# A change to a kernel

A Trainium2 kernel in raw Bass. Each change is traced through the code before it is run; then its result is given, and at the end why.

## The inputs

The reference program's inputs, by name, type and shape:

~~~text
L0_attn_hidden_states: float32 [1, 1024, 512]
L0_attn_up_w: float32 [128, 512]
L0_attn_gate_w: float32 [128, 512]
L0_attn_local_point: float32 [128]
L0_attn_local_approx_output: float32 [512, 128]
L0_attn_fuse_weight: float32 [512, 128, 6]
L0_attn_discount_factor: float32 [6]
L0_attn_ffn_gate_w: float32 [1248, 512]
L0_attn_ffn_up_w: float32 [1248, 512]
L0_attn_ffn_down_w: float32 [512, 1248]
L0_ffn_router_w: float32 [8, 512]
L0_ffn_router_b: float32 [8]
L0_ffn_A: float32 [8, 16, 512]
L0_ffn_Bm: float32 [8, 512, 16]
L1_attn_Wq: float32 [512, 512]
L1_attn_bq: float32 [512]
L1_attn_Wk: float32 [512, 512]
L1_attn_bk: float32 [512]
L1_attn_Wv: float32 [512, 512]
L1_attn_bv: float32 [512]
L1_attn_Wo: float32 [512, 512]
L1_attn_bo: float32 [512]
L1_ffn_base_W: float32 [512, 512]
L1_ffn_base_b: float32 [512]
L1_ffn_router_W: float32 [15, 512]
L1_ffn_router_b: float32 [15]
L1_ffn_A: float32 [8, 16, 512]
L1_ffn_B: float32 [8, 512, 16]
L1_ffn_expert_map: int32 [15]
~~~

## The kernel

This version passes the check below. Parts that the changes do not touch are left out, as marked.

~~~python
from contextlib import ExitStack
import numpy as np
import concourse.bass as bass
from concourse import mybir
F32 = mybir.dt.float32
F32R = mybir.dt.float32r
BF16 = mybir.dt.bfloat16
I32 = mybir.dt.int32
ALU = mybir.AluOpType
ACT = mybir.ActivationFunctionType
AX = mybir.AxisListType
P = 128
TOK, D = 1024, 512
KD = D // P
NT = TOK // P
HALF = TOK // 2
HT = HALF // P
FF = 1248
FC = -(-FF // P)
FSHORT = FF - (FC - 1) * P
ORDERS = 6
ORDER_MIN = 4
DELTA_MAX = 2.5
NE = 8
RANK = 16
SCALE0 = 8.0 / RANK
SCALE1 = 32.0 / 16.0
ROUTES = 2 * NE - 1
ROUTES_PAD = 16
HEADS, HD = 32, 16
GH = 4
GROUPS = HEADS // GH
QK_ROWS = 3 * HD
SIDE = 64
ST_ROWS = QK_ROWS + 2
DEN_COLS = GH * HALF // P
STACKS = 4
HEAD_ORDER = (0, 2, 1, 3)
EPS = 1e-5
MASKED = -1.0e30
SLOT = 1024
RESIDENT = ["lora_a", "lora_b"]
# ... lines 43 to 45 left out
RES_AT = {name: n for n, name in enumerate(RESIDENT)}
def weight_items():
    items, arrays = [], []
    def add(dest, name):
        if name not in arrays:
            arrays.append(name)
        items.append((dest, name))
    for half in range(2):
# ... lines 54 to 70 left out
ITEMS, ARRAYS = weight_items()
def lay_out_weights(w):
    def kxm(a):
        t = a.T
        return t.reshape(t.shape[0] // P, P, t.shape[1]).transpose(1, 0, 2)
# ... lines 76 to 79 left out
    at = {name: n for n, name in enumerate(ARRAYS)}
    def put(name, n, a):
        if a.ndim == 3:
            a = a.reshape(P, -1)
        out[at[name], :a.shape[0], n:n + a.shape[1]] = a
    def pair(name, left, right):
        v = out[at[name]].reshape(P, KD, 2, P)
        v[:, :, 0, :left.shape[2]] = left
        v[:, :, 1, :right.shape[2]] = right
# ... lines 89 to 122 left out
VEC_POINT, VEC_ROUTER0, VEC_ROUTER1, VEC_Q, VEC_K, VEC_V = 0, 1, 2, 3, 3 + KD, 3 + 2 * KD
VECS = VEC_V + KD
QSTEPS = [(0, j) for j in range(HT)] + [(1, j) for j in (0, 5, 1, 6, 2, 7, 3, 4)]
STEPS = len(QSTEPS)
DIAGONAL = [s for s, (half, j) in enumerate(QSTEPS) if j >= HT * half]
LAG = 2
NPROB = GH * (LAG + 1)
# ... lines 130 to 136 left out
MAX_UNITS = max_units()
UNITS = len(MAX_UNITS)
UNIT_COST = 128
MAX_START = 4
MAX_END = 3
VECTOR_COLUMNS = 400
SPLIT_AT = {(0, 0): "wo0", (0, 1): "wo1"}
INVERT_AT = (HT + LAG + 2, LAG + 3)
DIVIDE_AT = {(g, s): (g // 2 - 1, half) for g in range(2, GROUPS, 2) for half, s in ((0, 1), (1, 9))}
DIVIDE_AT[GROUPS - 1, STEPS - 2] = (KD - 1, 0)
OUT_PARTS = [(t, k) for t in range(HT) for k in range(KD - 1)]
OUT_AT = {}
for _n, (_t, _k) in enumerate(OUT_PARTS):
    OUT_AT.setdefault((GROUPS - 2, MAX_END + 3 + _n // 2), []).append((_t, _k))
    OUT_AT.setdefault((GROUPS - 1, 2 + _n * (STEPS - 2) // len(OUT_PARTS)), []).append((HT + _t, _k))
X_AFTER = (3, 4)
def step_width(s):
    half, j = QSTEPS[s]
    return HALF - max(0, P * j - HALF * half)
def per_bank(s):
    return 2 if step_width(s) <= 2 * P else 1
def score_bank(s, place):
    hh = HEAD_ORDER[place]
    return (place, 0) if per_bank(s) == 1 else (hh // 2, hh % 2)
def banks_before(g, s):
    per_group = [GH // per_bank(n) for n in range(STEPS)]
    return g * sum(per_group) + sum(per_group[:s])
RING = 3
WIDE_RING = RING + 2
WIDE_FROM = banks_before(GROUPS - 2, MAX_END + 1)
assert WIDE_FROM % RING == 0
def score_place(b):
    return b % RING if b < WIDE_FROM else (b - WIDE_FROM) % WIDE_RING
# ... lines 170 to 189 left out
MAX_PLAN = max_plan()
def extras(g, s, hh):
    todo = list(MAX_PLAN.get((g, s, hh), []))
    if 1 <= g < GROUPS - 1 and (s, hh) == (MAX_END + 2, 0):
        todo.append(("m", g + 1, 0))
    if hh == GH - 1:
        todo += [("o", t, k) for t, k in OUT_AT.get((g, s), [])]
    return todo
def psum_users():
    users = [("x", 0), ("x", 1)]
    for half in range(2):
        users += [("s", half), ("f", half * FC), ("l", half)]
        for c in range(1, FC):
            users.append(("f", half * FC + c))
            if c in X_AFTER:
                users.append(("x", 2 + 2 * half + X_AFTER.index(c)))
    users += [("r", 0)] + [(which, m) for m in range(2) for which in ("q", "k")]
    users += [("a", 0), ("w", 0)]
    for g in range(2):
        users += [("max", UNITS * g + u) for u in range(UNITS)] + [("q", 2 + g), ("m", g), ("k", 2 + g)]
    users += [(kind, k) for g in range(GROUPS) for s in range(STEPS) for hh in range(GH)
              for kind, k, part in extras(g, s, hh) if kind != "o" or part == 0]
    users = [(user, (2 * (n % 2), 2 * (n % 2) + 1)) for n, user in enumerate(users)]
    return users + [(("last", n), (2 * n, 2 * n + 1)) for n in range(2)]
USERS = psum_users()
USER_AT = {u: n for n, (u, _) in enumerate(USERS)}
def build(nc, stream, router1, x_in, vec, bias_rows, discount, expert_map, heads_dram, den_dram, out):
    nodes = ExitStack()
    with nodes:
        def sem(name):
            return nodes.enter_context(nc.semaphore(name))
        def sb(stack, name, shape, dt=F32):
            return stack.enter_context(nc.sbuf_tensor(name, shape, dt))
        ident = sb(nodes, "ident", [P, P])
# ... lines 224 to 235 left out
        vec_sb = sb(nodes, "vec_sb", [P, VECS])
# ... lines 237 to 272 left out
        block1 = ExitStack()
# ... lines 274 to 276 left out
        attn_hi = sb(block1, "attn_hi", [P, KD, TOK], F32R)
        attn_lo = sb(block1, "attn_lo", [P, KD, TOK], F32R)
        v_sb = sb(block1, "v_sb", [P, NT, HEADS // 2, 3 * HD])
        probs = sb(block1, "probs", [P, NPROB, HALF])
        u_sb = sb(block1, "u_sb", [P, 2, HALF])
        hw1 = [sb(block1, f"hw1_{n}", [P, TOK], F32R) for n in ("hi", "lo")]
        den = sb(block1, "den", [P, 2, DEN_COLS])
        u_all, den_all = stage[:, 0, :], stage[:, 1, :]
        maxcol = sb(block1, "maxcol", [P, 2, GH, NT])
        maxrest = sb(block1, "maxrest", [P, 2, GH, NT // 2])
        negm = sb(block1, "negm", [GH * NT, 2, 2, P], F32R)
# ... lines 288 to 295 left out
        slot = [nodes.enter_context(nc.psum_tensor(f"slot{n}", [P, 2, 512], F32)) for n in range(2)]
        bank = [nodes.enter_context(nc.psum_tensor(f"bank{n}", [P, 512], F32)) for n in range(4)]
        S = {name: sem(name) for name in (
# ... lines 299 to 307 left out
            "max_ready max_free max_joined m_ready m_free "
            "q_stored k_stored stacks0 stacks1 stacks2 stacks3 negm_landed0 negm_landed1 "
            "st_ready exp_done masked pv_done u_free u_landed0 u_landed1 "
            "den_landed0 den_landed1 den_inverted den_stored den_spread0 den_spread1 last_den last_f last_hi last_lo "
            "attn_f attn_hi_ready attn_lo_ready y_biased y_added o_ready o_free last_ready out_sb_ready stored dve k_ones blank "
        ).split()}
        def queries(g):
            if g % STACKS == STACKS - 1:
                return xt_hi[:, KD - 2:, :]
            return qst[:, g % STACKS]
        def keys(g):
            if g % STACKS == STACKS - 1:
                return xt_lo[:, KD - 2:, :]
            return kst[:, g % STACKS]
        def head_rows(hh, rows):
            side = hh // 2
            return slice(SIDE * side, SIDE * side + rows)
        def wide(ap, *dims):
            return bass.AP(ap.tensor, ap.offset, [ap.ap[0], *[list(d) for d in dims]])
        def slot_of(user):
            return slot[USERS[USER_AT[user]][1][0] // 2]
        def bank_of(user):
            n = USERS[USER_AT[user]][1][0]
            return slot[n // 2][:, n % 2, :]
        def freed(user):
            n = USER_AT[user]
            waits = []
            for b in USERS[n][1]:
                before = [u for u, at in USERS[:n] if b in at]
                if before:
                    kind, k = before[-1]
                    waits.append((S["t_lo"], 7 * k + 1) if kind == "s" else (S[f"{kind}_free"], k + 1))
            return waits[:1] if len(set(str(w) for w in waits)) == 1 else waits
        def h_done(k):
            half, c = k // FC, k % FC
            return (S["out_ready"], HT * (half + 1)) if c == FC - 1 else (S["h_used"], (FC - 1) * half + c + 1)
        def x_bank(q, n):
            return slot_of(("x", q))[:, n, :] if q < 6 else bank[2 * (q - 6) + n][:, :]
        def o_bank(t):
            return slot_of(("last", t // 2))[:, t % 2, :] if t < 4 else bank[t - 4][:, :]
        def score_ps(b):
            n = score_place(b)
            return bank[n][:, :] if n < RING else slot[n - RING][:, 1, :]
        def wait_slot(pe, user):
            for f in freed(user):
                pe.wait_ge(*f)
        item_at, ring_at = {}, {}
# ... lines 355 to 358 left out
        def ring_of(name, half=0):
            n = item_at[(name, half)]
            r = ring_at[n] % 2
            return n, ring_hi[:, r, :], ring_lo[:, r, :]
# ... lines 363 to 384 left out
        def res(name):
            return res_hi[:, RES_AT[name], :], res_lo[:, RES_AT[name], :]
# ... lines 387 to 389 left out
        def natural(which, m, part):
            if m % 2:
                return (attn_hi, attn_lo)[part][:, 2 + "qk".index(which), :]
            return (qst, kst)["qk".index(which)][:, 2, part, :]
        block = nodes.enter_context(nc.Block())
        @block.sync
        def _(sp):
            def weights(n):
                if n >= 2:
                    sp.wait_ge(S["w_lo"], n - 1)
                sp.dma_start(stage[:, n % 2, :], stream[ARRAYS.index(ITEMS[n][1])]).then_inc(S[f"w_landed{n % 2}"], 16)
# ... lines 401 to 441 left out
            def neg_max(g):
                sp.wait_ge(S["m_free"], g + 1)
                for side in range(2):
                    for part in range(2):
                        row = queries(g)[SIDE * side + QK_ROWS + part:SIDE * side + QK_ROWS + part + 1].bitcast(F32)
                        columns = negm[2 * NT * side:2 * NT * (side + 1), g % 2, part, :].bitcast(F32)
                        sp.dma_start(row.rearrange("p b (i n) -> p (b i) n", n=P), columns
                                     ).then_inc(S[f"negm_landed{g % 2}"], 16)
            def gather(g, half):
                e = 2 * g + half
                columns = slice(half * HALF, (half + 1) * HALF)
                rows = [HD * (GH * (g % 2) + hh) for hh in range(GH)]
                u_at = [32 * hh + HD * (hh % 2) for hh in range(GH)]
                den_at = [32 * hh + HD * ((hh + 1) % 2) for hh in range(GH)]
                sp.wait_ge(S["u_free"], e + 1)
                if e == 0:
                    sp.wait_ge(S["w_lo"], len(ITEMS))
                if g % 2 == 0 and g > 0:
                    sp.wait_ge(S["attn_lo_ready"], 2 * (g // 2 - 1) + half + 1)
                for hh in range(GH):
                    if e == 2 * GROUPS - 1:
                        sp.dma_start(den_all[rows[hh]:rows[hh] + HD, columns], u_sb[den_at[hh]:den_at[hh] + HD, half, :]
                                     ).then_inc(S["last_den"], 16)
                    else:
                        sp.dma_start(den[P // GH * hh:P // GH * (hh + 1), half, :],
                                     u_sb[den_at[hh]:den_at[hh] + 1, half, :].rearrange("p (c n) -> p c n", n=DEN_COLS)
                                     ).then_inc(S[f"den_landed{half}"], 16)
                if e == 2 * GROUPS - 1:
                    return
                for hh in range(GH):
                    sp.dma_start(u_all[rows[hh]:rows[hh] + HD, columns], u_sb[u_at[hh]:u_at[hh] + HD, half, :]
                                 ).then_inc(S[f"u_landed{half}"], 16)
            def spread_den(g, half):
                e = 2 * g + half
                sp.wait_ge(S["den_inverted"], e + 1)
                sp.dma_start(den_dram[e].rearrange("h (c n) -> (h c) n", n=DEN_COLS), den[:, half, :]
                             ).then_inc(S["den_stored"], 16)
                sp.wait_ge(S["den_stored"], 16 * (e + 1))
                to = (slice(GH * HD * (g % 2), GH * HD * (g % 2 + 1)), slice(half * HALF, (half + 1) * HALF))
                sp.dma_start(den_all[to], bass.AP(den_dram.tensor, den_dram[e, 0].offset,
                                                  [[HALF, GH], [0, HD], [1, HALF]])
                             ).then_inc(S[f"den_spread{half}"], 16)
            store("q", 0)
            store("k", 0)
# ... lines 486 to 501 left out
            for g in range(GROUPS):
                for s in range(STEPS):
# ... lines 504 to 508 left out
                        neg_max(g + 1)
                    if s == INVERT_AT[1] + 1 and g > 0:
                        spread_den(g - 1, 1)
                    if s == HT + LAG:
                        gather(g, 0)
                    if s == INVERT_AT[0] + 1:
                        spread_den(g, 0)
            def store_out(t):
                sp.wait_ge(S["out_sb_ready"], t + 1)
                sp.dma_start(out[t], x_sb[:, t, :]).then_inc(S["stored"], 16)
            gather(GROUPS - 1, 1)
            for t in range(NT):
                store_out(t)
            sp.wait_ge(S["stored"], 16 * NT)
        @block.gpsimd
        def _(pool):
            pool.memset(ident[:], 0.0).then_inc(S["ident_ready"], 1)
            pool.wait_ge(S["ident_ready"], 1)
            pool.affine_select(out=ident[:], in_=ident[:], compare_op=ALU.not_equal, fill=1.0, base=0,
                               pattern=[[-1, P]], channel_multiplier=1).then_inc(S["ident_ready"], 1)
            pool.memset(eps_col[:], EPS).then_inc(S["const_ready"], 1)
            pool.memset(prob[:], -1.0).then_inc(S["const_ready"], 1)
            pool.memset(late_row[:].rearrange("p a n -> p (a n)"), 0.0).then_inc(S["const_ready"], 1)
            pool.memset(late_key[:].rearrange("p a n -> p (a n)"), 0.0).then_inc(S["const_ready"], 1)
            pool.dma_start(vec_sb[:], vec).then_inc(S["vec_landed"], 16)
            pool.dma_start(disc[:], discount.partition_broadcast(P)).then_inc(S["vec_landed"], 16)
            pool.dma_start(map_i[:], expert_map.partition_broadcast(P)).then_inc(S["vec_landed"], 16)
            pool.dma_start(rw_stage[:], router1).then_inc(S["vec_landed"], 16)
            for part in range(2):
                rows = slice(SIDE * part, SIDE * part + SIDE)
                pool.wait_ge(S["const_ready"], 4 + 2 * part)
                pool.affine_select(out=late_row[rows], in_=late_row[rows], compare_op=ALU.not_equal, fill=1.0,
                                   base=0, pattern=[[SIDE, 2], [-1, P]], channel_multiplier=1
                                   ).then_inc(S["const_ready"], 1)
                pool.affine_select(out=late_key[rows], in_=late_key[rows], compare_op=ALU.is_ge, fill=MASKED,
                                   base=0, pattern=[[SIDE, 2], [-1, P]], channel_multiplier=1
                                   ).then_inc(S["const_ready"], 1)
            pool.wait_ge(S["const_ready"], 8)
            pool.iota(expert_id[:], pattern=[[1, NE]], base=0, channel_multiplier=0,
                      allow_small_or_imprecise_dtypes=True).then_inc(S["const_ready"], 1)
            pool.wait_ge(S["out_free"], 8)
            for n, row in enumerate((base_bc, bo_bc)):
                pool.dma_start(row, bias_rows[n].partition_broadcast(P)).then_inc(S["bias_landed"], 16)
            pool.memset(v_sb[:, :, :, HD:2 * HD].rearrange("p t h d -> p (t h) d"), 1.0).then_inc(S["k_ones"], 1)
            pool.wait_ge(S["xn_ready"], 2 * NT)
            for g in range(2):
                pool.memset(keys(g).rearrange("p b n -> p (b n)").bitcast(F32), 1.0).then_inc(S["blank"], 1)
            pool.wait_ge(S["bias_landed"], 32)
            pool.tensor_tensor(bo_bc, bo_bc, base_bc, ALU.add).then_inc(S["k_ones"], 1)
            pool.wait_ge(S["k_ones"], 2)
            for t in range(NT):
                pool.wait_ge(S["v_done"], t + 1)
                pool.tensor_tensor(x_sb[:, t, :], x_sb[:, t, :], bo_bc, ALU.add).then_inc(S["y_biased"], 1)
            for t in range(NT):
                pool.wait_ge(S["y_free"], t + 1)
                pool.wait_ge(S["y_biased"], t + 1)
                pool.tensor_tensor(x_sb[:, t, :], x_sb[:, t, :], y_sb[t % 2], ALU.add).then_inc(S["y_added"], 1)
            for g in range(GROUPS):
                for s, (half, j) in enumerate(QSTEPS):
                    if s in DIAGONAL:
                        b = GH * (STEPS * g + s) % NPROB
                        pool.wait_ge(S["exp_done"], banks_before(g, s + 1))
                        part = probs[:, b:b + GH, 0:P]
                        pool.affine_select(out=part, in_=part, compare_op=ALU.is_ge, fill=0.0, base=0,
                                           pattern=[[0, GH], [1, P]], channel_multiplier=-1
                                           ).then_inc(S["masked"], 1)
        @block.scalar
        def _(act):
            def split_hi(n):
                dest, name = ITEMS[n]
                act.wait_ge(S[f"w_landed{n % 2}"], 16 * (n // 2 + 1))
                if dest == "ring" and ring_at[n] >= 2:
                    act.wait_ge(*ring_done(ring_at[n] - 2))
                if dest == "v0":
                    act.wait_ge(S["out_free"], 8)
                if dest == "base0":
                    act.wait_ge(S["q_stored"], 32 * 2)
                    act.wait_ge(S["k_stored"], 32 * 2)
                if dest == "wo0":
                    act.wait_ge(S["k_ready"], KD)
                act.activation(destination(n)[0], stage[:, n % 2, :], ACT.Copy).then_inc(S["w_hi"], 1)
# ... lines 590 to 676 left out
            def project_hi(which, m):
                bias = vec_sb[:, VEC_Q + m:VEC_Q + m + 1] if which == "q" else vec_sb[:, VEC_K + m:VEC_K + m + 1]
                act.wait_ge(S[f"{which}_ready"], m + 1)
                if m >= 2:
                    act.wait_ge(S[f"{which}_stored"], 32 * (m - 1))
                if m == 3:
                    act.wait_ge(S["y_done"], NT)
                act.activation(natural(which, m, 0), slot_of((which, m))[:].rearrange("p a n -> p (a n)"), ACT.Identity,
                               bias=bias).then_inc(S[f"{which}_hi"], 1)
            def take_u(g, half):
                e = 2 * g + half
                act.wait_ge(S["pv_done"], STEPS * g + HT + NT * half)
                if g >= 1:
                    act.wait_ge(S[f"u_landed{half}"], 64 * g)
                    act.wait_ge(S[f"den_landed{half}"], 64 * g)
                act.activation(u_sb[:, e % 2, :], bank[3][:], ACT.Copy).then_inc(S["u_free"], 1)
            def attn_split_hi(m, half):
                k = 2 * m + half
                act.wait_ge(S["attn_f"], k + 1)
                if k == 0:
                    act.wait_ge(S["y_done"], NT)
                if m == 2:
                    act.wait_ge(S["q_stored"], 32 * KD)
                    act.wait_ge(S["k_stored"], 32 * KD)
                at = slice(half * HALF, (half + 1) * HALF)
                act.activation(attn_hi[:, m, at], u_all[:, at], ACT.Identity, bias=vec_sb[:, VEC_V + m:VEC_V + m + 1]
                               ).then_inc(S["attn_hi_ready"], 1)
            project_hi("q", 0)
            act.wait_ge(S["logit_ready"], 3)
            act.activation(prob[:, :, 0:ROUTES], logit[:, :, 0:ROUTES], ACT.Exp).then_inc(S["exp_ready"], 1)
# ... lines 707 to 734 left out
            for g in range(GROUPS):
                for s, (half, j) in enumerate(QSTEPS):
# ... lines 737 to 741 left out
                    if STEPS * g + s > LAG:
                        act.wait_ge(S["pv_done"], STEPS * g + s - LAG)
                    elif s == LAG:
                        act.wait_ge(S["y_added"], NT)
                    for place in range(GH // heads):
# ... lines 747 to 750 left out
                        act.activation(probs[:, to:to + heads, 0:n],
                                       score_ps(b)[:, 0:heads * n].rearrange("p (h n) -> p h n", n=n),
                                       ACT.Exp, scale=HD ** -0.5).then_inc(S["exp_done"], 1)
                    if (g, s - 1) in DIVIDE_AT:
                        attn_split_hi(*DIVIDE_AT[g, s - 1])
                    if (g, s) in SPLIT_AT:
                        split_hi(item_at[(SPLIT_AT[g, s], 0)])
            take_u(GROUPS - 1, 1)
            act.wait_ge(S["u_free"], 2 * GROUPS)
            for hh in range(GH):
                row, at = HD * (GH * ((GROUPS - 1) % 2) + hh), 32 * hh + HD * (hh % 2)
                act.dma_start(u_all[row:row + HD, HALF:], u_sb[at:at + HD, 1, :]).then_inc(S["u_landed1"], 16)
            for t in range(HT, NT):
                at = slice(t * P, (t + 1) * P)
                act.wait_ge(S["last_f"], t - HT + 1)
                act.activation(attn_hi[:, KD - 1, at], u_all[:, at], ACT.Identity,
                               bias=vec_sb[:, VEC_V + KD - 1:VEC_V + KD]).then_inc(S["last_hi"], 1)
        @block.tensor
        def _(pe):
            def product(out_ap, a, b, start, stop):
                pe.matmul(out_ap, a[0], b[0], start=start, stop=False)
                pe.matmul(out_ap, a[0], b[1], start=False, stop=False)
                return pe.matmul(out_ap, a[1], b[0], start=False, stop=stop)
# ... lines 774 to 791 left out
            def weight(name, half=0):
                n, hi, lo = ring_of(name, half)
                pe.wait_ge(S["w_lo"], n + 1)
                return tuple(t.rearrange("p (k m) -> p k m", k=KD) for t in (hi, lo))
# ... lines 796 to 824 left out
                def res_item(name):
                    return item_at[(f"res{RES_AT[name] // 2}", 0)]
# ... lines 827 to 874 left out
            def route_logits(n):
                return from_xt(slot_of(("r", 0))[0:ROUTES_PAD, n, :], (rw_hi, rw_lo), 0, ROUTES_PAD, n * HALF, HALF)
# ... lines 877 to 901 left out
            def maxima(u):
                g = u // UNITS
                i, slots, c, n = MAX_UNITS[u % UNITS]
                wait_slot(pe, ("max", u))
                if u % UNITS == 0:
                    pe.wait_ge(S[f"stacks{g % STACKS}"], 128 * (g // STACKS + 1) + 32 * (g % STACKS >= 2))
                    if g == 0:
                        pe.wait_ge(S["const_ready"], 8)
                diagonal = c + n == (i + 1) * P
                ps = slot_of(("max", u))
                for k, sl in enumerate(slots):
                    for side in range(2):
                        rows = slice(SIDE * side, SIDE * side + QK_ROWS)
                        last = pe.matmul(ps[:, side, k * n:(k + 1) * n], queries(g)[rows, sl, i * P:(i + 1) * P],
                                         keys(g)[rows, sl, c:c + n], start=(k == 0),
                                         stop=(k == len(slots) - 1 and not diagonal), skip_group_check=True)
                if diagonal:
                    for part in range(2):
                        for side in range(2):
                            rows = slice(SIDE * side, SIDE * side + SIDE)
                            for k in range(len(slots)):
                                last = pe.matmul(ps[:, side, (k + 1) * n - P:(k + 1) * n], late_row[rows, part, :],
                                                 late_key[rows, part, :], start=False,
                                                 stop=(part == 1 and k == len(slots) - 1), skip_group_check=True)
                last.then_inc(S["max_ready"], 1)
            def turn_maxima(g):
                pe.wait_ge(S["max_joined"], g + 1)
                wait_slot(pe, ("m", g))
                pe.transpose(slot_of(("m", g))[0:GH * NT, 0, 0:P],
                             maxcol[:, g % 2].rearrange("p h i -> p (h i)"), ident[:]).then_inc(S["m_ready"], 1)
# ... lines 932 to 994 left out
            def weigh_values(k):
                g, s = k // STEPS, k % STEPS
                half, j = QSTEPS[s]
                c0 = max(0, P * j - HALF * half)
                pe.wait_ge(S["exp_done"], banks_before(g, s + 1))
                if s in DIAGONAL:
                    pe.wait_ge(S["masked"], NT * g + DIAGONAL.index(s) + 1)
                if j == 0 and 2 * g + half > 0:
                    pe.wait_ge(S["u_free"], 2 * g + half)
                stop = s in (HT - 1, STEPS - 1)
                for hh in range(GH):
                    last = pe.matmul(bank[3][32 * hh:32 * hh + 2 * HD, c0:HALF], v_sb[:, j, (GH * g + hh) // 2, HD * (hh % 2):HD * (hh % 2 + 2)],
                                     probs[:, (GH * k + hh) % NPROB, 0:HALF - c0], start=(j == 0), stop=stop)
                last.then_inc(S["pv_done"], 1)
                return last
            def out_project(ps, t, k, start, stop):
                return product(ps, tuple(x[:, k, t * P:(t + 1) * P] for x in (attn_hi, attn_lo)),
                               tuple(x[:, k, :] for x in wo_w), start, stop)
            for g in range(GROUPS):
                for s in range(STEPS):
                    for hh in range(GH):
                        score(g, s, hh)
                        for kind, u, part in extras(g, s, hh):
                            if kind == "max":
                                maxima(u)
                            elif kind == "m":
                                turn_maxima(u)
                            elif kind == "o":
                                if part == 0:
                                    pe.wait_ge(S["w_lo"], len(ITEMS))
                                    pe.wait_ge(S["attn_lo_ready"], 2 * (KD - 2) + 1 + u // HT)
                                    wait_slot(pe, ("o", u))
                                last = out_project(slot_of(("o", u))[:, 0, :], u, part, part == 0, part == KD - 2)
# ... lines 1028 to 1032 left out
            for k in range(STEPS * GROUPS - LAG, STEPS * GROUPS):
                weigh_values(k)
            pe.wait_ge(S["attn_lo_ready"], 2 * KD - 1)
            pe.wait_ge(S["o_free"], NT)
            for t in range(HT):
                out_project(o_bank(t), t, KD - 1, True, True).then_inc(S["last_ready"], 1)
            pe.wait_ge(S["exp_done"], banks_before(GROUPS, 0))
            pe.wait_ge(S["u_free"], 2 * GROUPS)
            for t in range(HT, NT):
                pe.wait_ge(S["last_lo"], t - HT + 1)
                out_project(o_bank(t), t, KD - 1, True, True).then_inc(S["last_ready"], 1)
        @block.vector
        def _(dve):
            chain = [0]
            def then(ins):
                chain[0] += 1
                ins.then_inc(S["dve"], 1)
                dve.wait_ge(S["dve"], chain[0])
            def split_lo(n):
                dve.wait_ge(S["w_hi"], n + 1)
                hi, lo = destination(n)
                dve.tensor_tensor(lo, stage[:, n % 2, :], hi.bitcast(F32), ALU.subtract).then_inc(S["w_lo"], 1)
            def statistics(q):
                t0 = 2 * (q % 4)
# ... lines 1057 to 1066 left out
            def invert_std(q):
                t0 = 2 * (q % 4)
                dve.wait_ge(S["std_ready"], q + 1)
                then(dve.reciprocal(rstd[:, t0:t0 + 2], rstd[:, t0:t0 + 2]))
# ... lines 1071 to 1151 left out
            def take_out(t):
                dve.wait_ge(S["out_ready"], t + 1)
                dve.tensor_tensor(x_sb[:, t, :], bank[t % HT][:, :], x_sb[:, t, :], ALU.add
                                  ).then_inc(S["out_free"], 1)
# ... lines 1156 to 1273 left out
            def row_max(u):
                g = u // UNITS
                i, slots, c, n = MAX_UNITS[u % UNITS]
                dve.wait_ge(S["max_ready"], u + 1)
                if g >= 2 and u % UNITS == 0:
                    dve.wait_ge(S["m_ready"], g - 1)
                scores = slot_of(("max", u))[:, :, 0:len(slots) * n].rearrange("p b (k n) -> p b k n", n=n)
                per_head = (maxcol[:, g % 2, :, i] if c == 0 else maxrest[:, g % 2, :, i - NT // 2]
                            ).rearrange("p (b k) -> p b k", k=2)
                dve.tensor_reduce(per_head[:, :, slots[0]:slots[-1] + 1], scores, AX.X, ALU.max
                                  ).then_inc(S["max_free"], 1)
                if u % UNITS == UNITS - 1:
                    dve.wait_ge(S["max_free"], u + 1)
                    dve.tensor_tensor(maxcol[:, g % 2, :, NT // 2:], maxcol[:, g % 2, :, NT // 2:],
                                      maxrest[:, g % 2], ALU.max).then_inc(S["max_joined"], 1)
            def negate_max(g):
                row_major = slot_of(("m", g))[0:GH * NT, 0, 0:P]
                dve.wait_ge(S["m_ready"], g + 1)
                if g >= 2:
                    dve.wait_ge(S[f"negm_landed{g % 2}"], 64 * (g // 2))
                then(dve.tensor_scalar(negm[:, g % 2, 0, :], row_major, -1.0, None, ALU.mult))
                dve.scalar_tensor_tensor(negm[:, g % 2, 1, :], row_major, -1.0, negm[:, g % 2, 0, :].bitcast(F32),
                                         ALU.mult, ALU.subtract).then_inc(S["m_free"], 1)
            def invert_den(g, half):
                dve.wait_ge(S[f"den_landed{half}"], 64 * (g + 1))
                dve.reciprocal(den[:, half, :], den[:, half, :]).then_inc(S["den_inverted"], 1)
            def divide(m, half):
                at = slice(half * HALF, (half + 1) * HALF)
                dve.wait_ge(S[f"u_landed{half}"], 64 * (2 * m + 2))
                dve.wait_ge(S[f"den_spread{half}"], 16 * (2 * m + 2))
                dve.tensor_tensor(u_all[:, at], u_all[:, at], den_all[:, at], ALU.mult).then_inc(S["attn_f"], 1)
            def add_projected(t):
                dve.wait_ge(S["o_ready"], t + 1)
                dve.wait_ge(S["y_added"], NT)
                dve.tensor_tensor(x_sb[:, t, :], slot_of(("o", t))[:, 0, :], x_sb[:, t, :], ALU.add
                                  ).then_inc(S["o_free"], 1)
            def attn_split_lo(m, half):
                k = 2 * m + half
                at = slice(half * HALF, (half + 1) * HALF)
                dve.wait_ge(S["attn_hi_ready"], k + 1)
                dve.scalar_tensor_tensor(attn_lo[:, m, at], u_all[:, at], vec_sb[:, VEC_V + m:VEC_V + m + 1],
                                         attn_hi[:, m, at].bitcast(F32), ALU.add, ALU.subtract
                                         ).then_inc(S["attn_lo_ready"], 1)
            for t in range(NT):
                for u in range(UNITS * t // NT, UNITS * (t + 1) // NT):
# ... lines 1319 to 1330 left out
            for g in range(GROUPS):
                for s in range(STEPS):
                    for hh in range(GH):
                        for kind, u, k in extras(g, s, hh):
                            if kind == "max":
                                row_max(u)
                            elif kind == "m":
                                negate_max(u)
                            elif kind == "o" and k == KD - 2:
                                add_projected(u)
                    if s == INVERT_AT[1] and g > 0:
                        invert_den(g - 1, 1)
                    if s == INVERT_AT[0]:
                        invert_den(g, 0)
                    if (g, s) in DIVIDE_AT:
                        divide(*DIVIDE_AT[g, s])
                    if (g, s - 2) in DIVIDE_AT:
                        attn_split_lo(*DIVIDE_AT[g, s - 2])
                    if (g, s) in SPLIT_AT:
                        split_lo(item_at[(SPLIT_AT[g, s], 0)])
            attn_split_lo(KD - 1, 0)
            def take_out_project(t):
                dve.wait_ge(S["last_ready"], t + 1)
                dve.tensor_tensor(x_sb[:, t, :], o_bank(t), x_sb[:, t, :], ALU.add).then_inc(S["out_sb_ready"], 1)
            dve.wait_ge(S["o_free"], NT)
            for t in range(HT):
                take_out_project(t)
            dve.wait_ge(S["last_den"], 16 * GH)
            dve.wait_ge(S["u_landed1"], 64 * GROUPS)
            dve.wait_ge(S["den_spread1"], 16 * (GROUPS - 1))
            for t in range(HT, NT):
                at = slice(t * P, (t + 1) * P)
                rows = slice(GH * HD * ((GROUPS - 1) % 2), GH * HD * ((GROUPS - 1) % 2 + 1))
                then(dve.reciprocal(den_all[rows, at], den_all[rows, at]))
                dve.tensor_tensor(u_all[:, at], u_all[:, at], den_all[:, at], ALU.mult).then_inc(S["last_f"], 1)
                dve.wait_ge(S["last_hi"], t - HT + 1)
                dve.scalar_tensor_tensor(attn_lo[:, KD - 1, at], u_all[:, at], vec_sb[:, VEC_V + KD - 1:VEC_V + KD],
                                         attn_hi[:, KD - 1, at].bitcast(F32), ALU.add, ALU.subtract
                                         ).then_inc(S["last_lo"], 1)
                if t > HT:
                    take_out_project(t - 1)
            take_out_project(NT - 1)
def kernel(**inputs):
    import concourse.bacc as bacc
    from concourse.bass_utils import run_bass_kernel_spmd
    w = {k: np.asarray(v) for k, v in inputs.items()}
    stream, router1 = lay_out_weights(w)
    vec = np.zeros((P, VECS), np.float32)
    vec[:, VEC_POINT] = w["L0_attn_local_point"]
    vec[FSHORT:FSHORT + NE, VEC_ROUTER0] = w["L0_ffn_router_b"]
    vec[:ROUTES, VEC_ROUTER1] = w["L1_ffn_router_b"]
    vec[:, VEC_Q:VEC_Q + KD] = w["L1_attn_bq"].reshape(KD, P).T
    vec[:, VEC_K:VEC_K + KD] = w["L1_attn_bk"].reshape(KD, P).T
    vec[:, VEC_V:VEC_V + KD] = w["L1_attn_bv"].reshape(KD, P).T
    arrays = {
        "stream": stream, "router1": router1.reshape(P, -1),
        "x": np.ascontiguousarray(w["L0_attn_hidden_states"].reshape(NT, P, D)), "vec": vec,
        "bias_rows": np.stack([w["L1_ffn_base_b"], w["L1_attn_bo"]]),
        "discount": w["L0_attn_discount_factor"], "expert_map": w["L1_ffn_expert_map"],
    }
    nc = bacc.Bacc("TRN2", target_bir_lowering=False, num_devices=1,
                   dynamic_dma_scratch_size=2048)
    args = [nc.dram_tensor(f"in_{n}", a.shape, mybir.dt.from_np(a.dtype), kind="ExternalInput").ap()
            for n, a in arrays.items()]
    y = nc.dram_tensor("out_y", (NT, P, D), F32, kind="ExternalOutput").ap()
    heads_dram = nc.dram_tensor("heads_dram", (KD, 2, 2 * GH, 2 * HD, TOK), F32).ap()
    den_dram = nc.dram_tensor("den_dram", (2 * GROUPS, GH, HALF), F32).ap()
    build(nc, *args, heads_dram, den_dram, y)
    result = run_bass_kernel_spmd(nc, [{f"in_{n}": a for n, a in arrays.items()}], core_ids=[0])
    return result.results[0]["out_y"].reshape(1, TOK, D)
~~~

## The check

Each version is built for the chip and then run in the instruction-level simulator with its race detector on. The run must end, and the outputs must be finite and agree with the reference within bounds. A version can fail by a data race, a semaphore race, a deadlock, NaN or inf, wrong values, a read of memory that it has not written, or a refusal by the build. The simulator fills memory that was never written with NaN and refuses most reads of bytes that still belong to an earlier tile.

## Change 1, to the kernel above

~~~diff
--- before.py
+++ after.py
@@ -143,7 +143,12 @@
 SPLIT_AT = {(0, 0): "wo0", (0, 1): "wo1"}
 INVERT_AT = (HT + LAG + 2, LAG + 3)
 DIVIDE_AT = {(g, s): (g // 2 - 1, half) for g in range(2, GROUPS, 2) for half, s in ((0, 1), (1, 9))}
-DIVIDE_AT[GROUPS - 1, STEPS - 2] = (KD - 1, 0)
+DIVIDE_AT[GROUPS - 1, 1] = (KD - 1, 0)
+DIVIDE_AT[GROUPS - 1, 9] = (KD - 1, 1)
+TURN_AT = (GROUPS - 1, HT + LAG)
+TURN_BACK_AT = (GROUPS - 1, HT + LAG + 1)
+UPPER_HI_AT = (GROUPS - 1, HT + LAG + 2)
+UPPER_LO_AT = (GROUPS - 1, HT + LAG + 3)
 OUT_PARTS = [(t, k) for t in range(HT) for k in range(KD - 1)]
 OUT_AT = {}
 for _n, (_t, _k) in enumerate(OUT_PARTS):
@@ -194,6 +199,10 @@
         todo.append(("m", g + 1, 0))
     if hh == GH - 1:
         todo += [("o", t, k) for t, k in OUT_AT.get((g, s), [])]
+        if (g, s) == TURN_AT:
+            todo.append(("n", 0, 0))
+        if (g, s) == TURN_BACK_AT:
+            todo.append(("b", 0, 0))
     return todo
 def psum_users():
     users = [("x", 0), ("x", 1)]
@@ -209,8 +218,7 @@
         users += [("max", UNITS * g + u) for u in range(UNITS)] + [("q", 2 + g), ("m", g), ("k", 2 + g)]
     users += [(kind, k) for g in range(GROUPS) for s in range(STEPS) for hh in range(GH)
               for kind, k, part in extras(g, s, hh) if kind != "o" or part == 0]
-    users = [(user, (2 * (n % 2), 2 * (n % 2) + 1)) for n, user in enumerate(users)]
-    return users + [(("last", n), (2 * n, 2 * n + 1)) for n in range(2)]
+    return [(user, (2 * (n % 2), 2 * (n % 2) + 1)) for n, user in enumerate(users)]
 USERS = psum_users()
 USER_AT = {u: n for n, (u, _) in enumerate(USERS)}
 def build(nc, stream, router1, x_in, vec, bias_rows, discount, expert_map, heads_dram, den_dram, out):
@@ -281,6 +289,8 @@
         u_sb = sb(block1, "u_sb", [P, 2, HALF])
         hw1 = [sb(block1, f"hw1_{n}", [P, TOK], F32R) for n in ("hi", "lo")]
         den = sb(block1, "den", [P, 2, DEN_COLS])
+        by_token = sb(block1, "by_token", [P, GH * HD * (HT + 1)])
+        inverse = sb(block1, "inverse", [P, GH * HT])
         u_all, den_all = stage[:, 0, :], stage[:, 1, :]
         maxcol = sb(block1, "maxcol", [P, 2, GH, NT])
         maxrest = sb(block1, "maxrest", [P, 2, GH, NT // 2])
@@ -308,7 +318,8 @@
             "max_ready max_free max_joined m_ready m_free "
             "q_stored k_stored stacks0 stacks1 stacks2 stacks3 negm_landed0 negm_landed1 "
             "st_ready exp_done masked pv_done u_free u_landed0 u_landed1 "
-            "den_landed0 den_landed1 den_inverted den_stored den_spread0 den_spread1 last_den last_f last_hi last_lo "
+            "den_landed0 den_landed1 den_inverted den_stored den_spread0 den_spread1 "
+            "cleared n_ready n_free b_ready upper_hi b_free "
             "attn_f attn_hi_ready attn_lo_ready y_biased y_added o_ready o_free last_ready out_sb_ready stored dve k_ones blank "
         ).split()}
         def queries(g):
@@ -344,10 +355,22 @@
         def x_bank(q, n):
             return slot_of(("x", q))[:, n, :] if q < 6 else bank[2 * (q - 6) + n][:, :]
         def o_bank(t):
-            return slot_of(("last", t // 2))[:, t % 2, :] if t < 4 else bank[t - 4][:, :]
+            if t in (HT, HT + 1):
+                return bank[t - 2][:, :]
+            n = t % HT if t < HT else t - HT - 2
+            return slot[n // 2][:, n % 2, :]
         def score_ps(b):
             n = score_place(b)
             return bank[n][:, :] if n < RING else slot[n - RING][:, 1, :]
+        def numerator_ps(half):
+            return slot_of(("n", 0))[:, 0, :] if half == 0 else bank[0][:, :]
+        def upper_ps(half, part):
+            return slot_of(("b", 0))[:, 0, :] if half == 0 else bank[part][:, 0:HALF // 2]
+        def upper_columns(half, part):
+            return slice(0, HALF) if half == 0 else slice(HALF + part * HALF // 2, HALF + (part + 1) * HALF // 2)
+        upper = slice(GH * HD, 2 * GH * HD)
+        def divided(m):
+            return (slice(0, GH * HD), 2 * m + 1) if m == KD - 1 else (slice(0, P), 2 * m + 2)
         def wait_slot(pe, user):
             for f in freed(user):
                 pe.wait_ge(*f)
@@ -459,15 +482,9 @@
                 if g % 2 == 0 and g > 0:
                     sp.wait_ge(S["attn_lo_ready"], 2 * (g // 2 - 1) + half + 1)
                 for hh in range(GH):
-                    if e == 2 * GROUPS - 1:
-                        sp.dma_start(den_all[rows[hh]:rows[hh] + HD, columns], u_sb[den_at[hh]:den_at[hh] + HD, half, :]
-                                     ).then_inc(S["last_den"], 16)
-                    else:
-                        sp.dma_start(den[P // GH * hh:P // GH * (hh + 1), half, :],
-                                     u_sb[den_at[hh]:den_at[hh] + 1, half, :].rearrange("p (c n) -> p c n", n=DEN_COLS)
-                                     ).then_inc(S[f"den_landed{half}"], 16)
-                if e == 2 * GROUPS - 1:
-                    return
+                    sp.dma_start(den[P // GH * hh:P // GH * (hh + 1), half, :],
+                                 u_sb[den_at[hh]:den_at[hh] + 1, half, :].rearrange("p (c n) -> p c n", n=DEN_COLS)
+                                 ).then_inc(S[f"den_landed{half}"], 16)
                 for hh in range(GH):
                     sp.dma_start(u_all[rows[hh]:rows[hh] + HD, columns], u_sb[u_at[hh]:u_at[hh] + HD, half, :]
                                  ).then_inc(S[f"u_landed{half}"], 16)
@@ -509,14 +526,13 @@
                         neg_max(g + 1)
                     if s == INVERT_AT[1] + 1 and g > 0:
                         spread_den(g - 1, 1)
-                    if s == HT + LAG:
+                    if s == HT + LAG and g < GROUPS - 1:
                         gather(g, 0)
-                    if s == INVERT_AT[0] + 1:
+                    if s == INVERT_AT[0] + 1 and g < GROUPS - 1:
                         spread_den(g, 0)
             def store_out(t):
                 sp.wait_ge(S["out_sb_ready"], t + 1)
                 sp.dma_start(out[t], x_sb[:, t, :]).then_inc(S["stored"], 16)
-            gather(GROUPS - 1, 1)
             for t in range(NT):
                 store_out(t)
             sp.wait_ge(S["stored"], 16 * NT)
@@ -559,6 +575,7 @@
             for t in range(NT):
                 pool.wait_ge(S["v_done"], t + 1)
                 pool.tensor_tensor(x_sb[:, t, :], x_sb[:, t, :], bo_bc, ALU.add).then_inc(S["y_biased"], 1)
+            pool.memset(by_token[:, 0:GH * HD], 0.0).then_inc(S["cleared"], 1)
             for t in range(NT):
                 pool.wait_ge(S["y_free"], t + 1)
                 pool.wait_ge(S["y_biased"], t + 1)
@@ -699,8 +716,13 @@
                     act.wait_ge(S["q_stored"], 32 * KD)
                     act.wait_ge(S["k_stored"], 32 * KD)
                 at = slice(half * HALF, (half + 1) * HALF)
-                act.activation(attn_hi[:, m, at], u_all[:, at], ACT.Identity, bias=vec_sb[:, VEC_V + m:VEC_V + m + 1]
-                               ).then_inc(S["attn_hi_ready"], 1)
+                rows = divided(m)[0]
+                act.activation(attn_hi[rows, m, at], u_all[rows, at], ACT.Identity,
+                               bias=vec_sb[rows, VEC_V + m:VEC_V + m + 1]).then_inc(S["attn_hi_ready"], 1)
+            def upper_hi(half, part):
+                act.wait_ge(S["b_ready"], half + part + 1)
+                act.activation(attn_hi[upper, KD - 1, upper_columns(half, part)], upper_ps(half, part)[upper],
+                               ACT.Identity, bias=vec_sb[upper, VEC_V + KD - 1:VEC_V + KD]).then_inc(S["upper_hi"], 1)
             project_hi("q", 0)
             act.wait_ge(S["logit_ready"], 3)
             act.activation(prob[:, :, 0:ROUTES], logit[:, :, 0:ROUTES], ACT.Exp).then_inc(S["exp_ready"], 1)
@@ -753,18 +775,13 @@
                                        ACT.Exp, scale=HD ** -0.5).then_inc(S["exp_done"], 1)
                     if (g, s - 1) in DIVIDE_AT:
                         attn_split_hi(*DIVIDE_AT[g, s - 1])
+                    if (g, s) == UPPER_HI_AT:
+                        upper_hi(0, 0)
                     if (g, s) in SPLIT_AT:
                         split_hi(item_at[(SPLIT_AT[g, s], 0)])
             take_u(GROUPS - 1, 1)
-            act.wait_ge(S["u_free"], 2 * GROUPS)
-            for hh in range(GH):
-                row, at = HD * (GH * ((GROUPS - 1) % 2) + hh), 32 * hh + HD * (hh % 2)
-                act.dma_start(u_all[row:row + HD, HALF:], u_sb[at:at + HD, 1, :]).then_inc(S["u_landed1"], 16)
-            for t in range(HT, NT):
-                at = slice(t * P, (t + 1) * P)
-                act.wait_ge(S["last_f"], t - HT + 1)
-                act.activation(attn_hi[:, KD - 1, at], u_all[:, at], ACT.Identity,
-                               bias=vec_sb[:, VEC_V + KD - 1:VEC_V + KD]).then_inc(S["last_hi"], 1)
+            for n in range(2):
+                upper_hi(1, n)
         @block.tensor
         def _(pe):
             def product(out_ap, a, b, start, stop):
@@ -1010,6 +1027,22 @@
             def out_project(ps, t, k, start, stop):
                 return product(ps, tuple(x[:, k, t * P:(t + 1) * P] for x in (attn_hi, attn_lo)),
                                tuple(x[:, k, :] for x in wo_w), start, stop)
+            def turn_numerators(half):
+                pe.wait_ge(S["u_free"], 2 * (GROUPS - 1) + half + 1)
+                for t in range(HT):
+                    last = pe.transpose(numerator_ps(half)[:, t * P:(t + 1) * P], u_sb[:, half, t * P:(t + 1) * P],
+                                        ident[:])
+                last.then_inc(S["n_ready"], 1)
+            def turn_back(half):
+                pe.wait_ge(S["n_free"], half + 1)
+                if half == 0:
+                    pe.wait_ge(S["cleared"], 1)
+                for t in range(HT):
+                    part, at = (0, t) if half == 0 else (t // 2, t % 2)
+                    last = pe.transpose(upper_ps(half, part)[:, at * P:(at + 1) * P],
+                                        by_token[:, GH * HD * t:GH * HD * (t + 2)], ident[:])
+                    if t == HT - 1 or half == 1 and t == 1:
+                        last.then_inc(S["b_ready"], 1)
             for g in range(GROUPS):
                 for s in range(STEPS):
                     for hh in range(GH):
@@ -1019,6 +1052,12 @@
                                 maxima(u)
                             elif kind == "m":
                                 turn_maxima(u)
+                            elif kind == "n":
+                                wait_slot(pe, ("n", 0))
+                                turn_numerators(0)
+                            elif kind == "b":
+                                wait_slot(pe, ("b", 0))
+                                turn_back(0)
                             elif kind == "o":
                                 if part == 0:
                                     pe.wait_ge(S["w_lo"], len(ITEMS))
@@ -1033,13 +1072,20 @@
             for k in range(STEPS * GROUPS - LAG, STEPS * GROUPS):
                 weigh_values(k)
             pe.wait_ge(S["attn_lo_ready"], 2 * KD - 1)
+            pe.wait_ge(S["b_free"], 1)
             pe.wait_ge(S["o_free"], NT)
+            pe.wait_ge(S["exp_done"], banks_before(GROUPS, 0))
             for t in range(HT):
                 out_project(o_bank(t), t, KD - 1, True, True).then_inc(S["last_ready"], 1)
-            pe.wait_ge(S["exp_done"], banks_before(GROUPS, 0))
-            pe.wait_ge(S["u_free"], 2 * GROUPS)
+                if t == 1:
+                    turn_numerators(1)
+            turn_back(1)
+            pe.wait_ge(S["attn_lo_ready"], 2 * KD)
             for t in range(HT, NT):
-                pe.wait_ge(S["last_lo"], t - HT + 1)
+                if t % 2 == 0:
+                    pe.wait_ge(S["b_free"], 2 + (t - HT) // 2)
+                if t >= HT + 2:
+                    pe.wait_ge(S["out_sb_ready"], t - HT - 1)
                 out_project(o_bank(t), t, KD - 1, True, True).then_inc(S["last_ready"], 1)
         @block.vector
         def _(dve):
@@ -1299,9 +1345,27 @@
                 dve.reciprocal(den[:, half, :], den[:, half, :]).then_inc(S["den_inverted"], 1)
             def divide(m, half):
                 at = slice(half * HALF, (half + 1) * HALF)
-                dve.wait_ge(S[f"u_landed{half}"], 64 * (2 * m + 2))
-                dve.wait_ge(S[f"den_spread{half}"], 16 * (2 * m + 2))
-                dve.tensor_tensor(u_all[:, at], u_all[:, at], den_all[:, at], ALU.mult).then_inc(S["attn_f"], 1)
+                rows, groups = divided(m)
+                dve.wait_ge(S[f"u_landed{half}"], 64 * groups)
+                dve.wait_ge(S[f"den_spread{half}"], 16 * groups)
+                dve.tensor_tensor(u_all[rows, at], u_all[rows, at], den_all[rows, at], ALU.mult
+                                  ).then_inc(S["attn_f"], 1)
+            def divide_by_token(half):
+                dve.wait_ge(S["n_ready"], half + 1)
+                if half == 1:
+                    dve.wait_ge(S["b_ready"], 1)
+                ps = numerator_ps(half)
+                then(dve.reciprocal(inverse[:].rearrange("p (a b) -> p a b", b=2), wide(ps[:, HD:], (4 * HD, 2 * HT), (HD, 2))))
+                dve.tensor_tensor(by_token[:, GH * HD:].rearrange("p (a b d) -> p a b d", b=2, d=HD),
+                                  wide(ps, (4 * HD, 2 * HT), (3 * HD, 2), (1, HD)),
+                                  wide(inverse[:], (2, 2 * HT), (1, 2), (0, HD)), ALU.mult).then_inc(S["n_free"], 1)
+            def upper_lo(half, part):
+                at = upper_columns(half, part)
+                dve.wait_ge(S["upper_hi"], half + part + 1)
+                dve.scalar_tensor_tensor(attn_lo[upper, KD - 1, at], upper_ps(half, part)[upper],
+                                         vec_sb[upper, VEC_V + KD - 1:VEC_V + KD],
+                                         attn_hi[upper, KD - 1, at].bitcast(F32), ALU.add, ALU.subtract
+                                         ).then_inc(S["b_free"], 1)
             def add_projected(t):
                 dve.wait_ge(S["o_ready"], t + 1)
                 dve.wait_ge(S["y_added"], NT)
@@ -1311,8 +1375,9 @@
                 k = 2 * m + half
                 at = slice(half * HALF, (half + 1) * HALF)
                 dve.wait_ge(S["attn_hi_ready"], k + 1)
-                dve.scalar_tensor_tensor(attn_lo[:, m, at], u_all[:, at], vec_sb[:, VEC_V + m:VEC_V + m + 1],
-                                         attn_hi[:, m, at].bitcast(F32), ALU.add, ALU.subtract
+                rows = divided(m)[0]
+                dve.scalar_tensor_tensor(attn_lo[rows, m, at], u_all[rows, at], vec_sb[rows, VEC_V + m:VEC_V + m + 1],
+                                         attn_hi[rows, m, at].bitcast(F32), ALU.add, ALU.subtract
                                          ).then_inc(S["attn_lo_ready"], 1)
             for t in range(NT):
                 for u in range(UNITS * t // NT, UNITS * (t + 1) // NT):
@@ -1336,40 +1401,33 @@
                                 row_max(u)
                             elif kind == "m":
                                 negate_max(u)
+                            elif kind == "n":
+                                divide_by_token(0)
                             elif kind == "o" and k == KD - 2:
                                 add_projected(u)
                     if s == INVERT_AT[1] and g > 0:
                         invert_den(g - 1, 1)
-                    if s == INVERT_AT[0]:
+                    if s == INVERT_AT[0] and g < GROUPS - 1:
                         invert_den(g, 0)
+                    if (g, s) == UPPER_LO_AT:
+                        upper_lo(0, 0)
                     if (g, s) in DIVIDE_AT:
                         divide(*DIVIDE_AT[g, s])
                     if (g, s - 2) in DIVIDE_AT:
                         attn_split_lo(*DIVIDE_AT[g, s - 2])
                     if (g, s) in SPLIT_AT:
                         split_lo(item_at[(SPLIT_AT[g, s], 0)])
-            attn_split_lo(KD - 1, 0)
             def take_out_project(t):
                 dve.wait_ge(S["last_ready"], t + 1)
                 dve.tensor_tensor(x_sb[:, t, :], o_bank(t), x_sb[:, t, :], ALU.add).then_inc(S["out_sb_ready"], 1)
             dve.wait_ge(S["o_free"], NT)
-            for t in range(HT):
+            take_out_project(0)
+            divide_by_token(1)
+            take_out_project(1)
+            for n in range(2):
+                upper_lo(1, n)
+            for t in range(2, NT):
                 take_out_project(t)
-            dve.wait_ge(S["last_den"], 16 * GH)
-            dve.wait_ge(S["u_landed1"], 64 * GROUPS)
-            dve.wait_ge(S["den_spread1"], 16 * (GROUPS - 1))
-            for t in range(HT, NT):
-                at = slice(t * P, (t + 1) * P)
-                rows = slice(GH * HD * ((GROUPS - 1) % 2), GH * HD * ((GROUPS - 1) % 2 + 1))
-                then(dve.reciprocal(den_all[rows, at], den_all[rows, at]))
-                dve.tensor_tensor(u_all[:, at], u_all[:, at], den_all[:, at], ALU.mult).then_inc(S["last_f"], 1)
-                dve.wait_ge(S["last_hi"], t - HT + 1)
-                dve.scalar_tensor_tensor(attn_lo[:, KD - 1, at], u_all[:, at], vec_sb[:, VEC_V + KD - 1:VEC_V + KD],
-                                         attn_hi[:, KD - 1, at].bitcast(F32), ALU.add, ALU.subtract
-                                         ).then_inc(S["last_lo"], 1)
-                if t > HT:
-                    take_out_project(t - 1)
-            take_out_project(NT - 1)
 def kernel(**inputs):
     import concourse.bacc as bacc
     from concourse.bass_utils import run_bass_kernel_spmd
~~~

### Trace

1. Hunks. Constants: HT=4, NT=8, KD=4, GROUPS=8, STEPS=12, LAG=2, RING=3.
- DIVIDE_AT gains (7,1)→(3,0) and (7,9)→(3,1). TURN_AT=(7,6), TURN_BACK_AT=(7,7), UPPER_HI_AT=(7,8), UPPER_LO_AT=(7,9).
- `extras` adds users ("n",0) and ("b",0); the "last" users go.
- New SBUF `by_token` [128,320] and `inverse` [128,16]; new semaphores cleared, n_ready, n_free, b_ready, upper_hi, b_free.
- `o_bank` is remapped; `numerator_ps`, `upper_ps` and `divided` are new.
- SP drops gather and spread for group 7.
- Pool zeroes `by_token[:, 0:64]`.
- ACT splits by `rows` and gains `upper_hi`; its tail DMAs go.
- PE gains `turn_numerators`, `turn_back` and a new tail.
- DVE gains `divide_by_token`, `upper_lo` and a new tail.

2. Do the lower-row counts close? `divided(3)` gives rows 0:64 and groups=7. Gathers run for g=0..6: u_landed reaches 448=64·7 and den_spread 112=16·7.
- spread_den(6,0) is at (6,9), before divide(3,0) at (7,1).
- invert_den(6,1) is at (7,5) and spread_den(6,1) at (7,6), before divide(3,1) at (7,9).
- attn_split_hi runs at (7,2) and (7,10); attn_split_lo at (7,3) and (7,11). attn_lo_ready ends at 8=2·KD, which PE waits for.
- The call of gather(6,1) is left out. `take_u(7,half)` waits u_landed and den_landed ≥ 448, so u_sb is not overwritten under group 6's DMAs.

3. Slot parity of the users. OUT_AT for g=6: t=0..3 start at s=6, 7, 9, 10. For g=7, s=2+n·10//12, so part 0 of tiles 4..7 falls at s=2, 4, 7, 9 and part 2 at s=3, 6, 8, 11. The user order is o4, o5, n, o6, b, o7 with alternating slots: o4=A, o5=B, n=A, o6=B, b=A, o7=B.
- n waits o_free≥5: o4 is added at (7,3).
- o6 waits o_free≥6: o5 is added at (7,6).
- b waits n_free≥1; o7 waits o_free≥7.
- o6 accumulates in B side 0 over s=7..8 while b transposes into A side 0, a different bank, so no written-bits are cleared under an open group. Score banks use side 1 of the slots only.

4. Can turn_numerators(0) block PE? At (7,6), hh=3, it waits u_free≥15, from take_u(7,0), which needs pv_done≥88, i.e. weigh_values(87), step 3 of group 7. With LAG=2 that is issued near s=5. For g < 7, SP's `gather(g, 0)` at s==6 waits on the corresponding count, u_free≥2g+1. The position of take_u in ACT's loop and of weigh_values in PE's loop is left out. The exps of step 6 need only scores already issued before the wait, and the printed lines give no cycle.

5. Layout of `divide_by_token`. After the transpose, tile t holds 128 columns: head 0 u at 0, den at 16; head 1 den 32, u 48; head 2 u 64, den 80; head 3 den 96, u 112.
- Reciprocal: offset 16, steps (64×8),(16×2) gives 16, 32, 80, 96, …, last 480. These are the dens in head order.
- Numerators: (64×8),(48×2),(1×16) gives 0, 48, 64, 112, …, last 511, inside the bank.
- `inverse` index 2a+b matches; one PSUM input only, both inputs start at partition 0. `then` orders the reciprocal before its reader.
- The output puts tile t at columns 64+64t.

6. `turn_back` reads columns 64t..64t+128. Output partitions 64:128 are tile t's four heads, the rows of group 7 in chunk 3. Columns 0:64 for t=0 are written by the Pool memset, ordered by `cleared`; the rest by n_free. Half 1's rewrite of `by_token` waits b_ready≥1, which rides on the last half-0 transpose; the Trainium skill, "TensorE: Matmul & The Clock Gate", says matmuls complete in program order. b_ready counts 1, 2, 3 match `half + part + 1`.

7. The b slot readers. ACT upper_hi waits b_ready; DVE upper_lo waits upper_hi, so they never share the bank. SBUF inputs of upper_lo both start at partition 64. PE's tail waits b_free≥1 before reusing A. Does the order at (7,8)/(7,9) cycle? ACT needs turn_back(0) at (7,7), which needs divide_by_token(0) at DVE (7,6), after add_projected(5), whose matmuls precede the turn on PE. No cycle forms.

8. Tail banks. o_bank: t=0..3 are slot0 side 0, slot0 side 1, slot1 side 0, slot1 side 1; t=4 bank[2]; t=5 bank[3]; t=6, 7 slot0 sides 0, 1.
- Side 1 and bank[0..2] are score banks; `exp_done` ≥ banks_before(8,0) now precedes all tail writes.
- t=0..3 read attn columns 0:512: lower rows by attn_lo_ready≥7, upper by b_free≥1.
- turn_numerators(1) writes bank[0] after u_free≥16, which also frees bank[3] for t=5.
- t=4 waits b_free≥2 (columns 512:768), t=6 b_free≥3 and out_sb_ready≥1, t=7 out_sb_ready≥2. DVE's order 0, 1, 2, … matches the counts.

9. Is bank[0] safe when turn_back(1) overwrites it? It waits n_free≥2, on the last DVE read of the numerators. Part 0 goes to bank[0] columns 0:256, part 1 to bank[1]. b_ready=2 fires after t=1, so ACT reads bank[0] while PE writes bank[1]. DVE upper_lo(1,0) reads bank[0] while ACT reads bank[1]. The Trainium skill, "PSUM — Partial Sum Buffer", forbids only the same bank and quadrant, so these pairs are legal.

10. Same-engine neighbours on DVE.
- `inverse` is rewritten in half 1 after the half-0 multiply read it; the wait b_ready≥1 follows from n_free≥1 through PE.
- divide(3,0) rewrites u_all rows 0:64, landed by gather(6,0), which waited attn_lo_ready≥5.
- attn_lo chunk 3 gets rows 0:64 and 64:128 from separate instructions on disjoint partitions.

11. Earlier tenants of attn chunk 3. `natural("k", odd m)` aliases attn_hi/lo[:,3]. attn_split_hi at m==2 waits k_stored≥128 on ACT at (6,2), before upper_hi in ACT's order; upper_lo follows upper_hi. That chain covers the new writers.

12. Tail deadlock check. PE: waits, t0, t1, numerators(1), t2, t3, turn_back(1) on n_free 2. DVE: take(0), divide_by_token(1) on n_ready 2, take(1), upper_lo on ACT, which waits b_ready 2 after take_u(7,1). Each wait is met by earlier work. Tile 7's add at (7,11) precedes attn_split_lo(3,1) and gives o_free=8.

13. Space and aliasing. The growth is 1280+64=1344 bytes per partition in block1; most allocations are left out, so the total cannot be formed. The kernel reuses xt_hi and stage for other data, which suggests tight space. The Pool memset comes after waits on xn_ready and v_done, later than the existing v_sb memset in the same block; whether block1 overlays earlier tensors is left out.

14. Weighing. No printed line yields a fault. The riskiest new access is turn_back(1) writing bank[0] over the numerators, closed by `pe.wait_ge(S["n_free"], half + 1)`. Remaining risks lie in unseen lines: SBUF room for 1344 bytes first, then the placement of take_u(7,0). The version is expected to pass.

Verdict before the run: it passes the check (chance of passing: 69 in 100).

### Result

The version passed the check. It also gave the right result on a Trainium2 chip.

## Why change 1 passed

A near version failed with a data race:

~~~text
PsumBankConflict: PSUM bank conflict (core 0): DVE READ(bank1) and the earlier Activation READ(bank1) both use PSUM bank 5, partitions 64-95, and nothing orders them: the earlier instruction is Activation instruction #496 and engine DVE is only synchronized with Activation instructions through #495.
Prior Instruction I-1924 : ACT Activation wait:S[b_ready]>=2 out=[dt.float32r@attn_hi_set+265984:[[4096, 64], [1, 256]]] in=[dt.float32@bank1_set+33024:[[512, 64], [1, 256]], dt.float32@vec_sb_set+974:[[15, 64], [1, 1]], 1, 0] func=ActivationFunctionType.Identity  update:S[upper_hi]++1
[cut]
~~~

From that version to this one (the hunks that bear on the fault; 4 others are left out):

~~~diff
--- before.py
+++ after.py
@@ -363,6 +363,10 @@
             n = score_place(b)
             return bank[n][:, :] if n < RING else slot[n - RING][:, 1, :]
-        def turned_ps(kind, half):
-            return slot_of((kind, 0))[:, 0, :] if half == 0 else bank["nb".index(kind)][:, :]
+        def numerator_ps(half):
+            return slot_of(("n", 0))[:, 0, :] if half == 0 else bank[0][:, :]
+        def upper_ps(half, part):
+            return slot_of(("b", 0))[:, 0, :] if half == 0 else bank[part][:, 0:HALF // 2]
+        def upper_columns(half, part):
+            return slice(0, HALF) if half == 0 else slice(HALF + part * HALF // 2, HALF + (part + 1) * HALF // 2)
         upper = slice(GH * HD, 2 * GH * HD)
         def divided(m):
@@ -716,7 +720,7 @@
                 act.activation(attn_hi[rows, m, at], u_all[rows, at], ACT.Identity,
                                bias=vec_sb[rows, VEC_V + m:VEC_V + m + 1]).then_inc(S["attn_hi_ready"], 1)
-            def upper_hi(half, a, b):
-                act.wait_ge(S["b_ready"], half + 1)
-                act.activation(attn_hi[upper, KD - 1, half * HALF + a:half * HALF + b], turned_ps("b", half)[upper, a:b],
+            def upper_hi(half, part):
+                act.wait_ge(S["b_ready"], half + part + 1)
+                act.activation(attn_hi[upper, KD - 1, upper_columns(half, part)], upper_ps(half, part)[upper],
                                ACT.Identity, bias=vec_sb[upper, VEC_V + KD - 1:VEC_V + KD]).then_inc(S["upper_hi"], 1)
             project_hi("q", 0)
@@ -1035,7 +1039,9 @@
                     pe.wait_ge(S["cleared"], 1)
                 for t in range(HT):
-                    last = pe.transpose(turned_ps("b", half)[:, t * P:(t + 1) * P],
+                    part, at = (0, t) if half == 0 else (t // 2, t % 2)
+                    last = pe.transpose(upper_ps(half, part)[:, at * P:(at + 1) * P],
                                         by_token[:, GH * HD * t:GH * HD * (t + 2)], ident[:])
-                last.then_inc(S["b_ready"], 1)
+                    if t == HT - 1 or half == 1 and t == 1:
+                        last.then_inc(S["b_ready"], 1)
             for g in range(GROUPS):
                 for s in range(STEPS):
@@ -1349,13 +1355,13 @@
                 if half == 1:
                     dve.wait_ge(S["b_ready"], 1)
-                ps = turned_ps("n", half)
+                ps = numerator_ps(half)
                 then(dve.reciprocal(inverse[:].rearrange("p (a b) -> p a b", b=2), wide(ps[:, HD:], (4 * HD, 2 * HT), (HD, 2))))
                 dve.tensor_tensor(by_token[:, GH * HD:].rearrange("p (a b d) -> p a b d", b=2, d=HD),
                                   wide(ps, (4 * HD, 2 * HT), (3 * HD, 2), (1, HD)),
                                   wide(inverse[:], (2, 2 * HT), (1, 2), (0, HD)), ALU.mult).then_inc(S["n_free"], 1)
-            def upper_lo(half, a, b, count):
-                at = slice(half * HALF + a, half * HALF + b)
-                dve.wait_ge(S["upper_hi"], count)
-                dve.scalar_tensor_tensor(attn_lo[upper, KD - 1, at], turned_ps("b", half)[upper, a:b],
+            def upper_lo(half, part):
+                at = upper_columns(half, part)
+                dve.wait_ge(S["upper_hi"], half + part + 1)
+                dve.scalar_tensor_tensor(attn_lo[upper, KD - 1, at], upper_ps(half, part)[upper],
                                          vec_sb[upper, VEC_V + KD - 1:VEC_V + KD],
                                          attn_hi[upper, KD - 1, at].bitcast(F32), ALU.add, ALU.subtract
~~~

The easiest place to break is the tail, where ACT and DVE both read the turned-back second half out of PSUM. The Trainium skill, "PSUM — Partial Sum Buffer", states the rule: two engines must not touch one bank and quadrant at once, even two readers on disjoint columns.

In the near version `turned_ps("b", half)` put all 512 columns of half 1 in `bank[1]`. `upper_lo` waited on a `count` of `upper_hi` passed by calls that are not printed. The message shows a DVE read and an ACT read of bank1, partitions 64-95, with DVE synchronized through #495 and the read at #496. I-1924 waits `b_ready>=2` and reads 256 columns from offset 33024 = 64·512 + 256, so it is ACT's read of the second piece, columns 256:512 of the bank; the DVE read was ordered only after the ACT instruction just before it.

Here `upper_ps` returns `bank[part][:, 0:HALF // 2]`, so each bank has one ACT read, then one DVE read behind `dve.wait_ge(S["upper_hi"], half + part + 1)`, counts 2 and 3. `turn_back` signals `b_ready` at t=1 and t=3, so ACT reads `bank[0]` while PE writes only `bank[1]`. Its overwrite of the numerators in `bank[0]` follows `pe.wait_ge(S["n_free"], half + 1)`. This version also gave the right result on the chip; no chip run of the near version is shown.

The trace in hindsight. The forecast was right. Step 9 decided it: DVE reads `bank[0]` while ACT reads `bank[1]`, the pair that collided in the near version, though step 14 ranked the overwrite of `bank[0]` riskier.

Step 5's "last 480" is 16 + 64·7 + 16.

Step 2 (gather(6,1)), step 4 (placement of `take_u` and `weigh_values`) and step 13 (SBUF total, overlay under the memset) rested on left-out lines. The result settles them: the 1344 bytes fit, no deadlock arose, and no race was reported.

To carry over. When a PSUM result is split into column pieces that ACT and DVE read in a pipeline, check for each DVE read whether ACT's next piece lies in the same bank and quadrant; disjoint columns do not help, so the pieces need separate banks or a wait that covers the later read.
